# A change to a kernel

A Trainium2 kernel in raw Bass. Each change is traced through the code before it is run; then its result is given, and at the end why.

## The inputs

From the reference program:

~~~python
kernel_name = 'mk_vit_tower_d1_tok_img256_r4_304ad4'
~~~

The reference program's inputs, by name, type and shape:

~~~text
x: float32 [4, 64, 64, 64]
L0_tok_conv1_w: float32 [16, 64]
L0_tok_conv1_b: float32 [16]
L0_tok_bn_gamma: float32 [16]
L0_tok_bn_beta: float32 [16]
L0_tok_bn_mean: float32 [16]
L0_tok_bn_var: float32 [16]
L0_tok_conv2_w: float32 [9, 16]
L0_tok_conv2_b: float32 [9]
L0_attn_Wq: float32 [64, 64]
L0_attn_bq: float32 [64]
L0_attn_Wk: float32 [64, 64]
L0_attn_bk: float32 [64]
L0_attn_Wv: float32 [64, 64]
L0_attn_bv: float32 [64]
L0_ffn_router_w: float32 [32, 64]
L0_ffn_router_b: float32 [32]
L0_ffn_W1: float32 [32, 64, 16]
L0_ffn_b1: float32 [32, 16]
L0_ffn_W2: float32 [32, 16, 64]
L0_ffn_b2: float32 [32, 64]
~~~

## The kernel

This version passes the check below. Parts that the changes do not touch are left out, as marked.

~~~python
import numpy as np
# ... lines 2 to 7 stand in the diff
ALU = mybir.AluOpType
ACT = mybir.ActivationFunctionType
AX_X = mybir.AxisListType.X
ds = bass.ds
B, C, IMG, W = 4, 64, 64, 64
O, TAPS = 16, 9
D = W
HH = 2
TILES = IMG // HH
S = TILES * 128
QB = 1024
BT = QB // 128
NQ = S // QB
BLOCKS = B * NQ
E, H = 32, 16
FT = E * H // 128
RING = 4
SCALE = float(D) ** -0.5
EPS = 1e-5
BIG = 2.0 ** 100
# ... lines 28 to 35 stand in the diff
    for name, n in parts.items():
        out[name] = (at, at + n)
        at += n
    return out, at
ONCE_AT, ONCE_N = columns(ONCE)
KEPT_AT, KEPT_N = columns(KEPT)
SLOTS = {
# ... lines 43 to 56 left out
    15: ["fin", "g0", "g1"],
    16: ["nm0", "nm1"],
}
PRE = ("c1", "tap", "xt", "g", "nm")
# ... lines 61 to 80 stand in the diff
    def __init__(self, b, lo, hi, attend, post, pre, slots=SLOTS, before=None):
        self.b, self.lo, self.hi = b, lo, hi
        self.attend, self.post, self.pre = attend, post, pre
        self.slots = {g: [n for n in names if (pre if n.startswith(PRE) else post)]
                      for g, names in slots.items()}
        order = [n for g in sorted(self.slots) for n in self.slots[g]]
        self.bank, self.nth, self.high = {}, {}, {}
# ... lines 88 to 106 left out
    def filled(self, name, qb):
        return self.fills_before(name, qb) + 1
    def highs(self, name, qb, part=0):
        return self.highs_before(name, qb) + (part + 1)
    def block(self, qb):
# ... lines 112 to 123 stand in the diff
    out = []
    for s in spec:
        out.append(Body(*s, before=out[-1] if out else None))
# ... lines 127 to 133 stand in the diff
            return ctx.enter_context(nc.sbuf_tensor(name, shape, dt))
        def sem(name):
            return ctx.enter_context(nc.semaphore(name))
        xin = sb("xin", [128, 2, TILES + 2, W])
        hres = sb("hres", [128, 2 * TILES, D])
# ... lines 139 to 141 left out
        xn_block = sb("xn_block", [128, BT, D])
        keys = sb("keys", [128, 2, TILES, D])
        last_keys = sb("last_keys", [128, 2, D])
        keys_t = sb("keys_t", [128, 2, S], F32R)
        g_high = sb("g_high", [128, S], F32R)
        g_low = sb("g_low", [128, S], F32R)
        probs = sb("probs", [128, RING, QB])
        z_sb = sb("z_sb", [128, 512])
        h2 = sb("h2", [128, BT, D])
        y_block = sb("y_block", [128, BT, D])
        y_t = sb("y_t", [128, QB], F32R)
        logits = sb("logits", [128, BT, E])
        pick = sb("pick", [128, BT, E])
        onehot = sb("onehot", [128, BT, E])
        onehot_t = sb("onehot_t", [128, QB], F32R)
        hidden = sb("hidden", [128, FT, QB])
        o2_sb = sb("o2_sb", [128, 512])
        out_sb = sb("out_sb", [128, BT, D])
        centred = sb("centred", [128, BT, D])
        squares = sb("squares", [128, BT, D])
# ... lines 162 to 168 stand in the diff
        neg_max = sb("neg_max", [128, TILES])
        diag = sb("diag", [128, 2, 4, 128])
        w = sb("w", [128, KEPT_N])
        conv2_w = sb("conv2_w", [128, TAPS * 128], F32R)
        w1_high = sb("w1_high", [128, E * H], F32R)
        w1_low = sb("w1_low", [128, E * H], F32R)
        mask_w = sb("mask_w", [128, E * H], F32R)
        router_w = sb("router_w", [128, E, 2], F32R)
        wv_w = sb("wv_w", [128, 130])
        wqk = sb("wqk", [64, 2, 128])
# ... lines 179 to 186 stand in the diff
        ident = keep["ident"]
        w2 = keep["w2"].rearrange("p (f d) -> p f d", f=FT)
# ... lines 189 to 205 stand in the diff
        y_ready, onehot_ready = sem("y_ready"), sem("onehot_ready")
        out_ready, out_stored, out_sb_free = sem("out_ready"), sem("out_stored"), sem("out_sb_free")
        flag_ready = sem("flag_ready")
        g_tile_ready = sem("g_tile_ready")
        max_scores_ready, max_scores_read = sem("max_scores_ready"), sem("max_scores_read")
        diag_ready, shifted_ready = sem("diag_ready"), sem("shifted_ready")
        shifted_high_ready, shifted_split = sem("shifted_high_ready"), sem("shifted_split")
        block = ctx.enter_context(nc.Block())
        def by_parity(cols):
            return cols.rearrange("p (t a q) -> p t a q", a=2, q=128)
        def each_block(eng, body, run):
            if body.hi - body.lo == 1:
                run(body.lo)
            else:
                with eng.Fori(body.lo, body.hi) as qb:
# ... lines 221 to 232 stand in the diff
                sp.wait_ge(out_ready, body.posts(qb))
                for half in range(HH):
                    rows = out.rearrange("b (c h q t) w -> b q h c (t w)", c=C, h=HH, q=NQ)
                    sp.dma_start(rows[ds(img, 1), ds(row, 1), half, :, :].rearrange("b q c n -> (b q c) n"),
                                 out_sb[half * C:(half + 1) * C, :, :].rearrange("c t w -> c (t w)")
                                 ).then_inc(out_stored, 16)
# ... lines 239 to 292 stand in the diff
                    if name == "pz0":
                        pe.wait_ge(z_copied, body.posts(qb))
                    for j in range(2):
                        jj = 2 * int(name[2:]) + j
                        last = nc.tensor.matmul(bank[:, j * 130:(j + 1) * 130], z_sb[:, jj * 128:(jj + 1) * 128],
                                                wv_w[:, :], start=True, stop=True)
                elif name.startswith(("yt", "xt")):
                    src = y_block if name[0] == "y" else xn_block
# ... lines 301 to 307 stand in the diff
                elif name.startswith("g"):
                    c = int(name[1:])
                    xt = other(full, "xt")
                    pe.wait_ge(drained[body.bank[xt]], body.filled(xt, turn))
                    cols = keys_t[:, par, ds(qb * QB + c * 512, 512)]
                    nc.tensor.matmul(bank[:, :], a_high[:, :], cols, start=True, stop=False)
                    last = nc.tensor.matmul(bank[:, :], a_low[:, :], cols, start=False, stop=True)
                elif name.startswith("nm"):
                    c = int(name[2:])
                    pe.wait_ge(high_ready, body.highs(other(full, f"g{c}"), turn))
                    last = nc.tensor.matmul(bank[:, :], ones[:, :], g_square[:, c, :], start=True, stop=True)
                elif name == "lg":
                    pe.wait_ge(drained[body.bank["yt"]], body.filled("yt", qb))
# ... lines 321 to 338 left out
                elif name == "o2":
                    for f in range(FT):
                        for c in range(2):
                            pe.wait_ge(drained[body.bank[f"hid{2 * f + c}"]], body.filled(f"hid{2 * f + c}", qb))
                            nc.tensor.matmul(bank[64 * c:64 * c + 64, :], w2[:, f, :],
                                             hidden[:, f, c * 512:(c + 1) * 512], start=(f == 0), stop=False)
                    for c in range(2):
                        last = nc.tensor.matmul(bank[64 * c:64 * c + 64, :], keep["b2"],
                                                onehot_t[:, c * 512:(c + 1) * 512].bitcast(F32),
                                                start=False, stop=True)
                else:
                    pe.wait_ge(drained[body.bank["o2"]], body.filled("o2", qb))
                    for j in range(4):
# ... lines 352 to 395 stand in the diff
                        for part in range(4):
                            before = (r + 16 * b) * 8 + (4 * u + part - 1)
                            if later(before):
                                pe.wait_ge(max_scores_read, before)
                            for c in range(2):
                                k0 = part * QB + c * 512
                                last = nc.tensor.matmul(scores[:, part % 2, c * 512:(c + 1) * 512],
                                                        g_tile[:, u, :], keys_t[:, b % 2, k0:k0 + 512],
                                                        start=True, stop=True)
                            last.then_inc(max_scores_ready, 1)
                def shift(r):
                    for u in range(2):
                        pe.wait_ge(diag_ready, (r + 4 * b) * 2 + (u + 1))
                        before = (r + 4 * b) * 2 + (u - 1)
                        if later(before):
                            pe.wait_ge(shifted_split, before)
                        cols = keys_t[:, b % 2, ds(r * QB + u * 512, 512)]
                        nc.tensor.matmul(banks[u][:, :], a_high[:, :], cols, start=True, stop=False)
                        nc.tensor.matmul(banks[u][:, :], a_low[:, :], cols, start=False, stop=False)
# ... lines 415 to 422 stand in the diff
                shift(0)
                with pe.Fori(1, NQ) as r:
# ... lines 425 to 454 stand in the diff
        def _(act):
# ... lines 456 to 463 stand in the diff
                    nc.scalar.activation(conv1_full[64:128, :], bank[64:128, :], ACT.Relu, bias=bn[64:128, 1:2],
                                         scale=bn[64:128, 0:1]).then_inc(drained[k], 1)
                elif name.startswith(("yt", "xt")):
                    act.wait_ge(filled[k], body.filled(full, turn))
                    dst = by_parity(y_t[0:64, :] if name[0] == "y" else keys_t[0:64, par, ds(qb * QB, QB)])
                    for odd in range(2):
                        nc.scalar.copy(dst[:, :, odd, :], bank[64 * odd:64 * odd + 64, :].rearrange(
                            "p (t q) -> p t q", q=128)).then_inc(high_ready, 1)
                elif name.startswith("g"):
                    act.wait_ge(filled[k], body.filled(full, turn))
                    c = int(name[1:])
                    nc.scalar.activation(g_square[:, c, :], bank[:, :], ACT.Square)
                    nc.scalar.copy(g_high[:, ds(qb * QB + c * 512, 512)], bank[:, :]).then_inc(high_ready, 1)
                elif name.startswith("ot"):
                    act.wait_ge(filled[k], body.filled(full, turn))
                    c = int(name[2:])
                    nc.scalar.copy(onehot_t[0:E, c * 512:(c + 1) * 512], bank[0:E, :]).then_inc(drained[k], 1)
                elif name.startswith("hid"):
                    act.wait_ge(filled[k], body.filled(full, turn))
# ... lines 483 to 498 stand in the diff
                def tile(r, first_tile):
                    for u in range(2):
                        if not first_tile:
                            act.wait_ge(max_scores_ready, (r + 16 * b) * 8 + (4 * u - 4))
                        nc.scalar.copy(g_tile[:, u, :], g_high[:, ds((r * 2 + u) * 128, 128)]
                                       ).then_inc(g_tile_ready, 1)
                def shift(r):
                    for u in range(2):
                        act.wait_ge(shifted_ready, (r + 4 * b) * 2 + (u + 1))
                        nc.scalar.copy(g_high[:, ds(r * QB + u * 512, 512)], banks[u][:, :]
                                       ).then_inc(shifted_high_ready, 1)
                act.drain()
                tile(0, True)
                with act.Fori(1, TILES // 2) as r:
                    tile(r, False)
                with act.Fori(0, NQ) as r:
                    shift(r)
                act.drain()
            def shift_if_needed(b):
# ... lines 518 to 537 stand in the diff
        @block.vector
        def _(dve):
            V = nc.vector
            def settle():
                dve.drain()
# ... lines 543 to 557 left out
            def normalise(src):
                V.reduce_sum(total, src, AX_X)
                settle()
                V.scalar_tensor_tensor(centred[:, :, :], wide(total, D), -1.0 / D, src, ALU.mult, ALU.add)
                settle()
                V.tensor_tensor(squares[:, :, :], centred[:, :, :], centred[:, :, :], ALU.mult)
                settle()
                V.reduce_sum(total, squares[:, :, :], AX_X)
                settle()
                V.tensor_scalar(var, total, 1.0 / D, EPS, ALU.mult, ALU.add)
                settle()
                rsqrt(rstd, var, scratch)
            def write_normalised(dst):
                return V.tensor_tensor(dst[:, :, 1:D], centred[:, :, 1:D], wide(rstd, D - 1), ALU.mult)
# ... lines 572 to 608 stand in the diff
                    for odd in range(2):
                        dve.wait_ge(high_ready, body.highs(full, turn, odd))
                        last = V.tensor_tensor(low[:, :, odd, :], bank[64 * odd:64 * odd + 64, :].rearrange(
                            "p (t q) -> p t q", q=128), high[:, :, odd, :].bitcast(F32), ALU.subtract)
                    last.then_inc(drained[k], 1)
                elif name.startswith("g"):
                    cols = ds(qb * QB + int(name[1:]) * 512, 512)
                    dve.wait_ge(high_ready, body.highs(full, turn))
                    V.tensor_tensor(g_low[:, cols], bank[:, :], g_high[:, cols].bitcast(F32),
# ... lines 618 to 624 stand in the diff
                    both = bank[:, 0:260].rearrange("p (j a w) -> p j a w", j=2, a=2)
                    rs = stat[:, 4, :].rearrange("p (a j) -> p j a", a=2)[:, 2 * n:2 * n + 2, :]
                    V.reciprocal(rs, both[:, :, :, D])
                    settle()
                    rows = h2[:, :, :].rearrange("p (a j) w -> p j a w", a=2)[:, 2 * n:2 * n + 2]
                    V.tensor_tensor(rows, both[:, :, :, 0:D], wide(rs, D), ALU.mult).then_inc(drained[k], 1)
                    if n:
# ... lines 632 to 635 left out
                        write_normalised(y_block).then_inc(y_ready, 1)
# ... lines 637 to 653 left out
                elif name == "o2":
                    dve.wait_ge(filled[k], body.filled(full, turn))
                    V.tensor_copy(o2_sb[:, :], bank[:, :]).then_inc(drained[k], 1)
                elif name == "fin":
                    dve.wait_ge(filled[k], body.filled(full, turn))
                    dve.wait_ge(out_sb_free, body.posts(qb))
                    both = bank[:, :].rearrange("p (j a w) -> p j a w", j=4, a=2)
                    for a in range(2):
                        tiles = slice(4 * a, 4 * a + 4)
                        last = V.scalar_tensor_tensor(out_sb[:, tiles, :], both[:, :, a, :], 0.0, h2[:, tiles, :],
                                                      ALU.max, ALU.add)
                    last.then_inc(drained[k], 1)
                    settle()
# ... lines 667 to 675 stand in the diff
                def tile(r):
                    for u in range(2):
                        for part in range(4):
                            dve.wait_ge(max_scores_ready, (r + 16 * b) * 8 + (4 * u + part + 1))
                            V.reduce_max(max4[:, u, part:part + 1], scores[:, part % 2, :],
                                         AX_X).then_inc(max_scores_read, 1)
                        settle()
                        V.tensor_reduce(neg_max[:, ds(r * 2 + u, 1)], max4[:, u, :], AX_X, ALU.max, negate=True)
                def shift(r):
                    for u in range(2):
                        if later((r + 4 * b) * 2 + (u - 1)):
                            dve.wait_ge(shifted_ready, (r + 4 * b) * 2 + (u - 1))
                        V.tensor_tensor(diag[:, u, :, :], ident.unsqueeze(1).broadcast_to([128, 4, 128]),
                                        wide(neg_max[:, ds((r * 2 + u) * 4, 4)], 128), ALU.mult
                                        ).then_inc(diag_ready, 1)
                    for u in range(2):
                        cols = ds(r * QB + u * 512, 512)
                        dve.wait_ge(shifted_high_ready, (r + 4 * b) * 2 + (u + 1))
                        V.tensor_tensor(g_low[:, cols], banks[u][:, :], g_high[:, cols].bitcast(F32),
                                        ALU.subtract).then_inc(shifted_split, 1)
                with dve.Fori(0, TILES // 2) as r:
                    tile(r)
                settle()
# ... lines 699 to 710 stand in the diff
                with dve.Else():
# ... lines 712 to 742 stand in the diff
            settle()
            rsqrt(bn[:, 3:4], bn[:, 2:3], bn[:, 4:5])
            V.tensor_tensor(bn[:, 0:1], bn[:, 3:4], keep["bn"][:, 2:3], ALU.mult)
# ... lines 746 to 760 stand in the diff
def _pack(parts, at, n):
    buf = np.zeros((128, n), np.float32)
    for name, a in parts.items():
        lo, hi = at[name]
        buf[:a.shape[0], lo:hi] = a.reshape(a.shape[0], -1)
    return buf
def _less_row0(w, bias):
    main, base = np.array(w), np.zeros_like(w)
# ... lines 769 to 778 left out
    rm, rs = _less_row0(np.ascontiguousarray(a["L0_ffn_router_w"].T), a["L0_ffn_router_b"])
    w1 = np.ascontiguousarray(a["L0_ffn_W1"].transpose(1, 0, 2)).reshape(D, E * H)
    w1m, w1s = _less_row0(w1, a["L0_ffn_b1"].reshape(-1))
# ... lines 782 to 789 left out
    order = [4, 0, 1, 2, 3, 5, 6, 7, 8]
    w2c = np.zeros((4, HH, O, TAPS, HH, C), np.float32)
# ... lines 792 to 795 left out
    mask = np.full((E, E, H), -BIG, np.float32)
    mask[np.arange(E), np.arange(E)] = 0.0
# ... lines 798 to 800 left out
    once = _pack(dict(w2c=w2c.reshape(128, -1), w1m=twice(w1m, 0), w1b=twice(w1s, 0),
                      mask=mask.reshape(E, E * H), rm=twice(rm, 0), rb=twice(rs, 0),
                      wvm=value_diag(vm, 1.0), wvb=value_diag(vs, 0.0),
                      wqm=twice(qm.T, 1), wqb=twice(qs.T, 1), wkm=twice(km.T, 1), wkb=twice(ks.T, 1)),
                 ONCE_AT, ONCE_N)
# ... lines 806 to 817 left out
~~~

## The check

Each version is built for the chip and then run in the instruction-level simulator with its race detector on. The run must end, and the outputs must be finite and agree with the reference within bounds. A version can fail by a data race, a semaphore race, a deadlock, NaN or inf, wrong values, a read of memory that it has not written, or a refusal by the build. The simulator fills memory that was never written with NaN and refuses most reads of bytes that still belong to an earlier tile.

## Change 1, to the kernel above

~~~diff
--- before.py
+++ after.py
@@ -2,6 +2,7 @@
 import concourse.bass as bass
 from concourse import mybir
 from contextlib import ExitStack
+from typing import NamedTuple
 F32 = mybir.dt.float32
 F32R = mybir.dt.float32r
 I32 = mybir.dt.int32
@@ -28,8 +29,8 @@
 RSQRT_SEED = float(0x5F3759DF)
 SAFE_SCORE = 60.0
 NORM_LIMIT = 2 * SAFE_SCORE ** 2 / (SCALE ** 2 * (D + 1))
-ONCE = dict(w2c=TAPS * 128, w1m=E * H, w1b=E * H, mask=E * H, rm=E, rb=E, wvm=130, wvb=130,
-            wqm=128, wqb=128, wkm=128, wkb=128)
+ONCE = dict(w2c=TAPS * 128, wqm=128, wqb=128, wkm=128, wkb=128,
+            w1m=E * H, w1b=E * H, mask=E * H, rm=E, rb=E, wvm=130, wvb=130)
 KEPT = dict(ident=128, w1c=128, w2=FT * D, b2=D, desc=E, bn=5, b2c=TAPS, e0=128)
 def columns(parts):
     at, out = 0, {}
@@ -61,20 +62,21 @@
 SPLIT = ("yt", "xt", "g")
 NBANK = 3
 def opening_slots():
-    tail = {1: ["xt"], 4: ["g0", "g1"], 7: ["nm0", "nm1"]}
-    order = []
-    for i in range(NQ):
-        order.append(f"c1+{i}")
-        for t in range(TAPS):
-            if i:
-                order += [f"{n}+{i - 1}" for n in tail.get(t, [])]
-            order.append(f"tap{t}+{i}")
-    order += [f"{n}+{NQ - 1}" for t in sorted(tail) for n in tail[t]]
-    return {0: order}
+    taps = [[f"tap{t}@{i}" for t in range(TAPS)] for i in range(NQ + 1)]
+    def query_side(i):
+        return [f"g0@{i}", f"g1@{i}"], [f"nm0@{i}", f"nm1@{i}"]
+    g, nm = query_side(0)
+    slots = {-1: ["c1@0", *taps[0], "c1@1", *taps[1][:2], "xt@0", taps[1][2], *g, taps[1][3], *nm]}
+    for i in range(1, NQ + 1):
+        g, nm = query_side(i - 1) if i > 1 else ([], [])
+        s = (i - 1) * BT // 2
+        slots[s] = taps[i][2:5] if i > 1 else taps[i][4:5]
+        slots[s + 1] = g + taps[i][5:6]
+        slots[s + 2] = taps[i][6:7] + nm + taps[i][7:8]
+        slots[s + 3] = taps[i][8:] + ([f"c1@{i + 1}", *taps[i + 1][:2], f"xt@{i}"] if i < NQ else [])
+    return slots
 def base(name):
-    return name.split("+")[0]
-def ahead(name):
-    return int(name.split("+")[1]) if "+" in name else 0
+    return name.split("@")[0]
 def other(name, stage):
     return stage + name[len(base(name)):]
 class Body:
@@ -112,12 +114,20 @@
         return qb + NQ * self.b
     def posts(self, qb):
         return self.block(qb)
-    def pres(self, qb):
-        return self.block(qb) + (NQ + 1)
+    def prepares(self, name, qb):
+        if "@" in name:
+            i = int(name.split("@")[1])
+            return i // NQ, i % NQ, i + 1
+        return self.b + 1, qb, self.block(qb) + (NQ + 1)
+class Way(NamedTuple):
+    scores_ready: object
+    probs_ready: object
+    pv_done: object
 def later(count):
     return not isinstance(count, int) or count > 0
 def bodies():
-    spec = [(-1, 0, 1, False, False, True, opening_slots()), (0, 0, 1, True, False, True)]
+    end = {0: [f"{name}@{NQ}" for name in ("xt", "g0", "g1", "nm0", "nm1")]}
+    spec = [(0, 0, 1, True, False, True, opening_slots()), (0, 0, 1, False, False, True, end)]
     for b in range(B):
         spec.append((b, 1 if b == 0 else 0, NQ, True, True, b < B - 1))
     spec.append((B, 0, 1, False, True, False))
@@ -127,7 +137,7 @@
     return out
 def vit_block_kernel(nc, x, once, kept, out):
     plan = bodies()
-    opening, first, *rest = plan
+    opening, opening_end, *rest = plan
     epilogue = rest.pop()
     with ExitStack() as ctx:
         def sb(name, shape, dt=F32):
@@ -162,7 +172,7 @@
         stat = sb("stat", [128, 8, BT])
         g_square = sb("g_square", [128, 2, 512], F32R)
         ones = sb("ones", [128, 128], F32R)
-        norm_max = sb("norm_max", [128, 2 * NQ])
+        norm_max = sb("norm_max", [128, 2, 2 * NQ])
         flag = sb("flag", [128, 1], I32)
         g_tile = sb("g_tile", [128, 2, 128], F32R)
         max4 = sb("max4", [128, 2, 4])
@@ -179,8 +189,8 @@
         a_high = sb("a_high", [128, 128], F32R)
         a_low = sb("a_low", [128, 128], F32R)
         bn = sb("bn", [128, 8])
-        w1_f = centred[:, :, :].rearrange("p t d -> p (t d)")
-        router_f = squares[:, 0, 0:E]
+        w1_f = h2[:, :, :].rearrange("p t d -> p (t d)")
+        router_f = pick[:, 0, :]
         staged = hidden[:, :, :].rearrange("p f n -> p (f n)")[:, 0:ONCE_N]
         load = {n: staged[:, a:z] for n, (a, z) in ONCE_AT.items()}
         keep = {n: w[:, a:z] for n, (a, z) in KEPT_AT.items()}
@@ -189,17 +199,18 @@
         scores = ctx.enter_context(nc.psum_tensor("scores", [128, 2, QB], F32))
         z_ps = ctx.enter_context(nc.psum_tensor("z_ps", [128, 512], F32))
         banks = [ctx.enter_context(nc.psum_tensor(f"bank{k}", [128, 512], F32)) for k in range(NBANK)]
-        kept_loaded, once_loaded = sem("kept_loaded"), sem("once_loaded")
+        kept_loaded, once_loaded, once_rest_loaded = sem("kept_loaded"), sem("once_loaded"), sem("once_rest_loaded")
+        x_first_loaded = sem("x_first_loaded")
         x_loaded = [sem("x_loaded0"), sem("x_loaded1")]
         qk_weights_ready, a_written, a_high_ready = sem("qk_weights_ready"), sem("a_written"), sem("a_high_ready")
         bn_ready, weights_ready = sem("bn_ready"), sem("weights_ready")
+        constants_ready, pool_weights_ready = sem("constants_ready"), sem("pool_weights_ready")
         weights_high_ready = sem("weights_high_ready")
         filled = [sem(f"filled{k}") for k in range(NBANK)]
         drained = [sem(f"drained{k}") for k in range(NBANK)]
         high_ready = sem("high_ready")
-        scores_ready = sem("scores_ready")
-        probs_ready = sem("probs_ready")
-        pv_done = sem("pv_done")
+        usual = Way(sem("scores_ready"), sem("probs_ready"), sem("pv_done"))
+        again = Way(sem("scores_ready_again"), sem("probs_ready_again"), sem("pv_done_again"))
         z_copied = sem("z_copied")
         conv1_low_ready = sem("conv1_low_ready")
         xn_ready, keys_ready, last_keys_ready = sem("xn_ready"), sem("keys_ready"), sem("last_keys_ready")
@@ -221,12 +232,12 @@
                     run(qb)
         @block.sync
         def _(sp):
-            def load_image(b):
+            def load_image(b, lo, hi, loaded):
                 for half in range(HH):
-                    r0 = 1 - half
-                    i0 = half * (TILES - 1)
-                    sp.dma_start(xin[half * C:(half + 1) * C, b % 2, r0:r0 + TILES + 1, :],
-                                 x[b, :, i0:i0 + TILES + 1, :]).then_inc(x_loaded[b % 2], 16)
+                    r0, r1 = max(lo, 1 - half), min(hi, TILES + 2 - half)
+                    i0 = half * TILES + r0 - 1
+                    sp.dma_start(xin[half * C:(half + 1) * C, b % 2, r0:r1, :],
+                                 x[b, :, i0:i0 + r1 - r0, :]).then_inc(loaded, 16)
             def store_block(body, qb):
                 img = (qb + (NQ - 1)) // NQ + (body.b - 1)
                 row = (qb + (NQ - 1)) % NQ
@@ -239,54 +250,86 @@
                 sp.wait_ge(out_stored, body.posts(qb) * 32)
                 sp.sem_inc(out_sb_free, 1)
             sp.sem_inc(out_sb_free, 1)
-            sp.dma_start(staged, once).then_inc(once_loaded, 16)
+            early = ONCE_AT["wkb"][1]
             sp.dma_start(w[:, :], kept).then_inc(kept_loaded, 16)
-            load_image(0)
-            load_image(1)
+            load_image(0, 0, BT + 2, x_first_loaded)
+            sp.dma_start(staged[:, 0:early], once[:, 0:early]).then_inc(once_loaded, 16)
+            load_image(0, BT + 2, TILES + 2, x_loaded[0])
+            sp.dma_start(staged[:, early:], once[:, early:]).then_inc(once_rest_loaded, 16)
+            load_image(1, 0, TILES + 2, x_loaded[1])
             for body in rest:
                 if 1 <= body.b and body.b + 1 < B:
                     sp.wait_ge(xn_ready, NQ * body.b)
-                    load_image(body.b + 1)
+                    load_image(body.b + 1, 0, TILES + 2, x_loaded[(body.b + 1) % 2])
                 each_block(sp, body, lambda qb: store_block(body, qb))
             store_block(epilogue, 0)
             sp.wait_ge(out_stored, 32 * BLOCKS)
         @block.gpsimd
         def _(pool):
-            def copy_keys(body, qb):
-                pool.wait_ge(xn_ready, body.pres(qb))
-                nc.gpsimd.tensor_copy(keys[:, (body.b + 1) % 2, ds(qb * BT, BT), :],
+            P = nc.gpsimd
+            P.memset(xn_block[:, :, 0:1], 1.0)
+            P.memset(y_block[:, :, 0:1], 1.0)
+            P.memset(ones[:, :].bitcast(F32), 1.0)
+            pool.drain()
+            P.engine_nop().then_inc(constants_ready, 1)
+            P.memset(onehot_t[:, :].bitcast(F32), 0.0)
+            pool.wait_ge(once_rest_loaded, 16)
+            P.tensor_tensor(wv_w[:, :], load["wvm"], load["wvb"], ALU.subtract)
+            P.tensor_tensor(router_f, load["rm"], load["rb"], ALU.subtract)
+            P.tensor_tensor(w1_f, load["w1m"], load["w1b"], ALU.subtract)
+            pool.drain()
+            P.tensor_copy(router_w[:, :, 0], router_f)
+            P.tensor_copy(w1_high[:, :], w1_f)
+            P.tensor_copy(mask_w[:, :], load["mask"])
+            pool.drain()
+            P.tensor_tensor(router_w[:, :, 1], router_f, router_w[:, :, 0].bitcast(F32), ALU.subtract)
+            P.tensor_tensor(w1_low[:, :], w1_f, w1_high[:, :].bitcast(F32), ALU.subtract)
+            pool.drain()
+            P.engine_nop().then_inc(pool_weights_ready, 1)
+            def copy_keys(body, name, turn):
+                img, qb, count = body.prepares(name, turn)
+                pool.wait_ge(xn_ready, count)
+                nc.gpsimd.tensor_copy(keys[:, img % 2, ds(qb * BT, BT), :],
                                       xn_block[:, :, :]).then_inc(keys_ready, 1)
             def copy_last_keys(b):
                 if b:
-                    pool.wait_ge(pv_done, NQ * TILES * b)
+                    pool.wait_ge(usual.pv_done, NQ * TILES * b)
                 nc.gpsimd.tensor_copy(last_keys[:, :, :], keys[:, b % 2, TILES - 2:, :]).then_inc(last_keys_ready, 1)
             for i in range(NQ):
-                copy_keys(opening, i)
+                copy_keys(opening, f"xt@{i}", 0)
             pool.wait_ge(keys_ready, NQ)
             copy_last_keys(0)
-            for body in [first, *rest]:
+            copy_keys(opening, f"xt@{NQ}", 0)
+            for body in rest:
                 if body.b and body.b < B:
                     copy_last_keys(body.b)
                 if body.pre:
-                    each_block(pool, body, lambda qb: copy_keys(body, qb))
+                    each_block(pool, body, lambda qb: copy_keys(body, "xt", qb))
         @block.tensor
         def _(pe):
             def fill(body, full, turn):
                 k = body.bank[full]
                 bank = banks[k]
-                par = (body.b + 1) % 2
-                name, qb = base(full), turn + ahead(full)
+                name, qb = base(full), turn
+                if name.startswith(PRE):
+                    img, qb, prepared = body.prepares(full, turn)
+                    par = img % 2
                 before = body.fills_before(full, turn)
                 if later(before):
                     pe.wait_ge(drained[k], before)
                 if name == "c1":
-                    pe.wait_ge(x_loaded[par], 32 * ((body.b + 1) // 2 + 1))
+                    if full == "c1@0":
+                        pe.wait_ge(x_first_loaded, 32)
+                    else:
+                        pe.wait_ge(x_loaded[par], 32 * (img // 2 + 1))
                     last = nc.tensor.matmul(bank[:, :], keep["w1c"], xin[:, par, ds(qb * BT + 1, BT), :],
                                             start=True, stop=True)
                 elif name.startswith("tap"):
                     t = int(name[3:])
+                    if full == "tap0@0":
+                        pe.wait_ge(weights_ready, 1)
                     if t == 0:
-                        pe.wait_ge(conv1_low_ready, body.pres(qb))
+                        pe.wait_ge(conv1_low_ready, prepared)
                     last = nc.tensor.matmul(bank[:, :], conv2_w[:, t * 128:(t + 1) * 128], conv1_split[:, :],
                                             start=True, stop=True)
                 elif name.startswith("pz"):
@@ -301,7 +344,7 @@
                     if name == "yt":
                         pe.wait_ge(y_ready, body.posts(qb))
                     else:
-                        pe.wait_ge(xn_ready, body.pres(qb))
+                        pe.wait_ge(xn_ready, prepared)
                     for j in range(BT // 2):
                         last = nc.tensor.transpose(bank[:, j * 128:(j + 1) * 128],
                                                    src[:, 2 * j:2 * j + 2, :].rearrange("p a d -> p (a d)"), ident)
@@ -352,44 +395,60 @@
                         last = nc.tensor.transpose(bank[:, j * 128:(j + 1) * 128],
                                                    o2_sb[:, j * 128:(j + 1) * 128], ident)
                 last.then_inc(filled[k], 1)
-            def score(body, kt, qb):
-                par = body.b % 2
-                before = body.block(qb) * TILES + (kt - 1)
+            def score(way, b, kt, qb, block):
+                before = block * TILES + (kt - 1)
                 if later(before):
-                    pe.wait_ge(probs_ready, before)
-                lhs = keys_t[:, par, kt * 128:(kt + 1) * 128]
+                    pe.wait_ge(way.probs_ready, before)
+                lhs = keys_t[:, b % 2, kt * 128:(kt + 1) * 128]
                 for c in range(2):
                     cols = ds(qb * QB + c * 512, 512)
                     dst = scores[:, kt % 2, c * 512:(c + 1) * 512]
                     nc.tensor.matmul(dst, lhs, g_high[:, cols], start=True, stop=False)
                     last = nc.tensor.matmul(dst, lhs, g_low[:, cols], start=False, stop=True)
-                last.then_inc(scores_ready, 1)
-            def weigh(block, keys_of_tile, kt):
+                last.then_inc(way.scores_ready, 1)
+            def weigh(way, keys_of_tile, kt, block):
                 if kt == 0 and later(block):
                     pe.wait_ge(z_copied, block)
-                pe.wait_ge(probs_ready, block * TILES + (kt + 1))
+                pe.wait_ge(way.probs_ready, block * TILES + (kt + 1))
                 for c in range(2):
                     last = nc.tensor.matmul(z_ps[64 * c:64 * c + 64, :], keys_of_tile,
                                             probs[:, kt % RING, c * 512:(c + 1) * 512],
                                             start=(kt == 0), stop=(kt == TILES - 1))
-                last.then_inc(pv_done, 1)
+                last.then_inc(way.pv_done, 1)
             def run(body, qb):
+                par = body.b % 2
+                for name in body.slots.get(-1, []):
+                    fill(body, name, qb)
+                if body is opening:
+                    for name in ("g0@0", "g1@0"):
+                        pe.wait_ge(drained[body.bank[name]], body.filled(name, qb))
                 for g in range(TILES // 2):
                     if body.attend:
-                        score(body, 2 * g, qb)
-                        score(body, 2 * g + 1, qb)
+                        if body is opening and g * 2 % BT == 0:
+                            name = f"xt@{g * 2 // BT}"
+                            pe.wait_ge(drained[body.bank[name]], body.filled(name, qb))
+                        score(usual, body.b, 2 * g, qb, body.block(qb))
+                        score(usual, body.b, 2 * g + 1, qb, body.block(qb))
                     if g == 0 and body.post:
                         pe.wait_ge(last_keys_ready, (body.block(qb) + (NQ - 1)) // NQ)
                         for u in range(2):
-                            weigh(body.block(qb) - 1, last_keys[:, u, :], TILES - 2 + u)
+                            weigh(usual, last_keys[:, u, :], TILES - 2 + u, body.block(qb) - 1)
                     for name in body.slots.get(g, []):
                         fill(body, name, qb)
                     if body.attend and g:
+                        if body is opening and (2 * g - 2) % BT == 0:
+                            pe.wait_ge(keys_ready, (2 * g - 2) // BT + 1)
                         for kt in (2 * g - 2, 2 * g - 1):
-                            weigh(body.block(qb), keys[:, body.b % 2, kt, :], kt)
+                            weigh(usual, keys[:, par, kt, :], kt, body.block(qb))
                 for name in body.slots.get(TILES // 2, []):
                     fill(body, name, qb)
-            def find_max(b):
+            def attend_again():
+                for kt in range(TILES):
+                    score(again, 0, kt, 0, 0)
+                    if 0 < kt < TILES - 1:
+                        weigh(again, keys[:, 0, kt - 1, :], kt - 1, 0)
+                pe.wait_ge(again.probs_ready, TILES)
+            def find_max(b, after):
                 def tile(r):
                     for u in range(2):
                         pe.wait_ge(g_tile_ready, (r + 16 * b) * 2 + (u + 1))
@@ -415,8 +474,9 @@
                         nc.tensor.matmul(banks[u][:, :], keep["e0"],
                                          diag[:, u, :, :].rearrange("p j n -> p (j n)"),
                                          start=False, stop=True).then_inc(shifted_ready, 1)
-                if b:
-                    pe.wait_ge(probs_ready, TILES * NQ * b)
+                for k in range(NBANK):
+                    pe.wait_ge(drained[k], after.start[k])
+                pe.wait_ge(usual.probs_ready, max(TILES * NQ * b, TILES))
                 tile(0)
                 with pe.Fori(1, TILES // 2) as r:
                     tile(r)
@@ -425,30 +485,27 @@
                     shift(r)
                 pe.wait_ge(max_scores_read, 128 * (b + 1))
                 pe.wait_ge(shifted_split, 8 * (b + 1))
-            def shift_if_needed(b):
+            def shift_if_needed(b, after):
                 pe.wait_ge(flag_ready, b + 1)
                 with pe.If(pe.value_load(flag[0:1, 0:1], min_val=0, max_val=1)):
-                    find_max(b)
+                    find_max(b, after)
+                    if b == 0:
+                        attend_again()
                 with pe.Else():
                     pe.sem_inc(max_scores_ready, 4 * TILES)
                     pe.sem_inc(shifted_ready, S // 512)
             pe.wait_ge(qk_weights_ready, 1)
-            nc.tensor.matmul(banks[0][:, 0:128], wqk[:, 0, :], wqk[:, 1, :], start=True, stop=True).then_inc(a_written, 1)
+            nc.tensor.matmul(z_ps[:, 0:128], wqk[:, 0, :], wqk[:, 1, :], start=True, stop=True).then_inc(a_written, 1)
             pe.wait_ge(kept_loaded, 16)
-            pe.wait_ge(weights_ready, 1)
-            def prepared(body):
-                done = body.start
-                for k in range(NBANK):
-                    pe.wait_ge(drained[k], done[k])
-                pe.wait_ge(keys_ready, NQ * (body.b + 1))
             run(opening, 0)
-            prepared(first)
-            shift_if_needed(0)
-            run(first, 0)
-            for body in rest:
-                if body.b:
-                    prepared(body)
-                    shift_if_needed(body.b)
+            shift_if_needed(0, opening_end)
+            run(opening_end, 0)
+            for body, before in zip(rest, [opening_end, *rest]):
+                if 0 < body.b < B:
+                    for name in ("xt", "g0", "g1"):
+                        pe.wait_ge(drained[before.bank[name]], before.filled(name, NQ - 1))
+                    pe.wait_ge(keys_ready, NQ * (body.b + 1))
+                    shift_if_needed(body.b, body)
                 each_block(pe, body, lambda qb: run(body, qb))
             run(epilogue, 0)
         @block.scalar
@@ -456,8 +513,10 @@
             def drain(body, full, turn):
                 k = body.bank[full]
                 bank = banks[k]
-                par = (body.b + 1) % 2
-                name, qb = base(full), turn + ahead(full)
+                name, qb = base(full), turn
+                if name.startswith(PRE):
+                    img, qb, prepared = body.prepares(full, turn)
+                    par = img % 2
                 if name == "c1":
                     act.wait_ge(filled[k], body.filled(full, turn))
                     nc.scalar.activation(conv1_split[:, :], bank[:, :], ACT.Relu, bias=bn[:, 1:2], scale=bn[:, 0:1])
@@ -483,16 +542,18 @@
                     f, c = divmod(int(name[3:]), 2)
                     nc.scalar.activation(hidden[:, f, c * 512:(c + 1) * 512], bank[:, :],
                                          ACT.Relu).then_inc(drained[k], 1)
+            def exponentiate(way, kt, block):
+                n = block * TILES
+                act.wait_ge(way.scores_ready, n + (kt + 1))
+                if later(n + (kt + 1 - RING)):
+                    act.wait_ge(way.pv_done, n + (kt + 1 - RING))
+                nc.scalar.activation(probs[:, kt % RING, :], scores[:, kt % 2, :], ACT.Exp,
+                                     scale=SCALE).then_inc(way.probs_ready, 1)
             def run(body, qb):
-                for g in range(TILES // 2 + 1):
-                    if body.attend and g < TILES // 2:
+                for g in range(-1, TILES // 2 + 1):
+                    if body.attend and 0 <= g < TILES // 2:
                         for kt in (2 * g, 2 * g + 1):
-                            n = body.block(qb) * TILES
-                            act.wait_ge(scores_ready, n + (kt + 1))
-                            if later(n + (kt + 1 - RING)):
-                                act.wait_ge(pv_done, n + (kt + 1 - RING))
-                            nc.scalar.activation(probs[:, kt % RING, :], scores[:, kt % 2, :], ACT.Exp,
-                                                 scale=SCALE).then_inc(probs_ready, 1)
+                            exponentiate(usual, kt, body.block(qb))
                     for name in body.slots.get(g, []):
                         drain(body, name, qb)
             def find_max(b):
@@ -518,20 +579,23 @@
                 act.wait_ge(flag_ready, b + 1)
                 with act.If(act.value_load(flag[0:1, 0:1], min_val=0, max_val=1)):
                     find_max(b)
+                    if b == 0:
+                        act.wait_ge(usual.pv_done, TILES - 2)
+                        for kt in range(TILES):
+                            exponentiate(again, kt, 0)
                 with act.Else():
                     act.sem_inc(g_tile_ready, TILES)
                     act.sem_inc(shifted_high_ready, S // 512)
             act.wait_ge(once_loaded, 16)
-            nc.scalar.copy(mask_w[:, :], load["mask"])
             nc.scalar.copy(conv2_w[:, :], load["w2c"]).then_inc(weights_high_ready, 1)
             act.wait_ge(a_written, 1)
-            nc.scalar.copy(a_high[:, :], banks[0][:, 0:128]).then_inc(a_high_ready, 1)
+            nc.scalar.copy(a_high[:, :], z_ps[:, 0:128]).then_inc(a_high_ready, 1)
             act.wait_ge(bn_ready, 1)
             run(opening, 0)
             shift_if_needed(0)
-            run(first, 0)
+            run(opening_end, 0)
             for body in rest:
-                if body.b:
+                if 0 < body.b < B:
                     shift_if_needed(body.b)
                 each_block(act, body, lambda qb: run(body, qb))
             run(epilogue, 0)
@@ -572,37 +636,45 @@
             def residual(body, qb):
                 slot = qb + (NQ * (body.b % 2) + 2 * NQ - 1)
                 return hres[:, ds(slot % (2 * NQ) * BT, BT), :]
+            def layernorm(block, prepared):
+                settle()
+                normalise(block)
+                if later(prepared - 1):
+                    dve.wait_ge(keys_ready, prepared - 1)
+                write_normalised(xn_block).then_inc(xn_ready, 1)
             def drain(body, full, turn):
                 k = body.bank[full]
                 bank = banks[k]
-                par = (body.b + 1) % 2
-                name, qb = base(full), turn + ahead(full)
-                mine = hres[:, ds(qb * BT + par * TILES, BT), :]
+                name, qb = base(full), turn
+                if name.startswith(PRE):
+                    img, qb, prepared = body.prepares(full, turn)
+                    par = img % 2
                 if name == "c1":
                     dve.wait_ge(drained[k], body.filled(full, turn))
                     V.tensor_tensor(conv1_split[64:128, :], conv1_full[64:128, :],
                                     conv1_split[64:128, :].bitcast(F32), ALU.subtract).then_inc(conv1_low_ready, 1)
+                    if body is opening and prepared > 1:
+                        layernorm(hres[:, (prepared - 2) * BT:(prepared - 1) * BT, :], prepared - 1)
                 elif name.startswith("tap"):
                     t = int(name[3:])
+                    mine = hres[:, ds(qb * BT + par * TILES, BT), :]
                     dh, dw = divmod([4, 0, 1, 2, 3, 5, 6, 7, 8][t], 3)
                     lo, hi = max(0, 1 - dw), min(W, W + 1 - dw)
                     flt = bank[:, :].rearrange("p (r w) -> p r w", w=W)[:, :, lo:hi]
                     pix = xin[:, par, ds(qb * BT + dh, BT), lo + dw - 1:hi + dw - 1]
                     dst = mine if t == 0 else tap_product[:, t % 2, :, lo:hi]
-                    if t == 0:
-                        dve.wait_ge(x_loaded[par], 32 * ((body.b + 1) // 2 + 1))
+                    if full == "tap0@0":
+                        dve.wait_ge(x_first_loaded, 32)
+                    elif t == 0:
+                        dve.wait_ge(x_loaded[par], 32 * (img // 2 + 1))
                     dve.wait_ge(filled[k], body.filled(full, turn))
                     V.scalar_tensor_tensor(dst, flt, keep["b2c"][:, t:t + 1], pix, ALU.add,
                                            ALU.mult).then_inc(drained[k], 1)
                     settle()
                     if t:
                         V.tensor_tensor(mine[:, :, lo:hi], mine[:, :, lo:hi], dst, ALU.add)
-                    if t == TAPS - 1:
-                        settle()
-                        normalise(mine)
-                        if later(body.pres(qb) - 1):
-                            dve.wait_ge(keys_ready, body.pres(qb) - 1)
-                        write_normalised(xn_block).then_inc(xn_ready, 1)
+                    if t == TAPS - 1 and (body is not opening or prepared == NQ + 1):
+                        layernorm(mine, prepared)
                 elif name.startswith(("yt", "xt")):
                     high, low = (by_parity(y_t[r, :] if name[0] == "y" else keys_t[r, par, ds(qb * QB, QB)])
                                  for r in (slice(0, 64), slice(64, 128)))
@@ -618,7 +690,10 @@
                                     ALU.subtract).then_inc(drained[k], 1)
                 elif name.startswith("nm"):
                     dve.wait_ge(filled[k], body.filled(full, turn))
-                    V.reduce_max(norm_max[:, ds(qb * 2 + int(name[2:]), 1)], bank[:, :], AX_X).then_inc(drained[k], 1)
+                    V.reduce_max(norm_max[:, par, ds(qb * 2 + int(name[2:]), 1)], bank[:, :],
+                                 AX_X).then_inc(drained[k], 1)
+                    if full == f"nm1@{NQ - 1}":
+                        raise_flag(0)
                 elif name.startswith("pz"):
                     n = int(name[2:])
                     dve.wait_ge(filled[k], body.filled(full, turn))
@@ -667,9 +742,9 @@
                     V.engine_nop().then_inc(out_ready, 1)
             def run(body, qb):
                 if body.post:
-                    dve.wait_ge(pv_done, body.posts(qb) * TILES)
+                    dve.wait_ge(usual.pv_done, body.posts(qb) * TILES)
                     V.tensor_copy(z_sb[:, :], z_ps[:, :]).then_inc(z_copied, 1)
-                for g in range(TILES // 2 + 1):
+                for g in range(-1, TILES // 2 + 1):
                     for name in body.slots.get(g, []):
                         drain(body, name, qb)
             def find_max(b):
@@ -699,12 +774,15 @@
                 shift(0)
                 with dve.Fori(1, NQ) as r:
                     shift(r)
+            def raise_flag(b):
+                worst = stat[:, 6, 0:1]
+                settle()
+                V.reduce_max(worst, norm_max[:, b % 2, :], AX_X)
+                settle()
+                V.tensor_scalar(flag[:, :], worst, NORM_LIMIT, None, ALU.is_gt).then_inc(flag_ready, 1)
             def shift_if_needed(b):
-                worst = stat[:, 6, 0:1]
-                settle()
-                V.reduce_max(worst, norm_max[:, :], AX_X)
-                settle()
-                V.tensor_scalar(flag[:, :], worst, NORM_LIMIT, None, ALU.is_gt).then_inc(flag_ready, 1)
+                if b:
+                    raise_flag(b)
                 dve.wait_ge(flag_ready, b + 1)
                 with dve.If(dve.value_load(flag[0:1, 0:1], min_val=0, max_val=1)):
                     find_max(b)
@@ -712,31 +790,9 @@
                     dve.sem_inc(max_scores_read, 4 * TILES)
                     dve.sem_inc(diag_ready, S // 512)
                     dve.sem_inc(shifted_split, S // 512)
-            V.memset(onehot_t[:, :].bitcast(F32), 0.0)
-            V.memset(ones[:, :].bitcast(F32), 1.0)
-            V.memset(xn_block[:, :, 0:1], 1.0)
-            V.memset(y_block[:, :, 0:1], 1.0)
             for par in range(2):
                 V.memset(xin[0:64, par, 0:1, :], 0.0)
                 V.memset(xin[64:128, par, TILES + 1:TILES + 2, :], 0.0)
-            dve.wait_ge(once_loaded, 16)
-            V.tensor_tensor(wqk[:, 0, :], load["wqm"][0:64], load["wqb"][0:64], ALU.subtract)
-            V.tensor_tensor(wqk[:, 1, :], load["wkm"][0:64], load["wkb"][0:64],
-                            ALU.subtract).then_inc(qk_weights_ready, 1)
-            settle()
-            V.tensor_tensor(wv_w[:, :], load["wvm"], load["wvb"], ALU.subtract)
-            V.tensor_tensor(router_f, load["rm"], load["rb"], ALU.subtract)
-            V.tensor_tensor(w1_f, load["w1m"], load["w1b"], ALU.subtract)
-            settle()
-            V.tensor_copy(router_w[:, :, 0], router_f)
-            V.tensor_copy(w1_high[:, :], w1_f)
-            settle()
-            V.tensor_tensor(router_w[:, :, 1], router_f, router_w[:, :, 0].bitcast(F32), ALU.subtract)
-            V.tensor_tensor(w1_low[:, :], w1_f, w1_high[:, :].bitcast(F32), ALU.subtract)
-            dve.wait_ge(weights_high_ready, 1)
-            for p in (32, 96):
-                rows = slice(p, p + 32)
-                V.tensor_tensor(conv2_w[rows, :], load["w2c"][rows], conv2_w[rows, :].bitcast(F32), ALU.subtract)
             dve.wait_ge(kept_loaded, 16)
             V.tensor_scalar(bn[:, 2:3], keep["bn"][:, 4:5], EPS, None, ALU.add)
             V.tensor_tensor(bn[:, 5:6], keep["bn"][:, 0:1], keep["bn"][:, 1:2], ALU.subtract)
@@ -746,15 +802,25 @@
             settle()
             V.scalar_tensor_tensor(bn[:, 1:2], bn[:, 5:6], bn[:, 0:1], keep["bn"][:, 3:4], ALU.mult,
                                    ALU.add).then_inc(bn_ready, 1)
+            dve.wait_ge(once_loaded, 16)
+            V.tensor_tensor(wqk[:, 0, :], load["wqm"][0:64], load["wqb"][0:64], ALU.subtract)
+            V.tensor_tensor(wqk[:, 1, :], load["wkm"][0:64], load["wkb"][0:64],
+                            ALU.subtract).then_inc(qk_weights_ready, 1)
+            dve.wait_ge(weights_high_ready, 1)
+            for p in (32, 96):
+                rows = slice(p, p + 32)
+                V.tensor_tensor(conv2_w[rows, :], load["w2c"][rows], conv2_w[rows, :].bitcast(F32), ALU.subtract)
             dve.wait_ge(a_high_ready, 1)
-            V.tensor_tensor(a_low[:, :], banks[0][:, 0:128], a_high[:, :].bitcast(F32), ALU.subtract)
+            V.tensor_tensor(a_low[:, :], z_ps[:, 0:128], a_high[:, :].bitcast(F32), ALU.subtract)
             settle()
             V.engine_nop().then_inc(weights_ready, 1)
+            dve.wait_ge(constants_ready, 1)
             run(opening, 0)
             shift_if_needed(0)
-            run(first, 0)
+            run(opening_end, 0)
+            dve.wait_ge(pool_weights_ready, 1)
             for body in rest:
-                if body.b:
+                if 0 < body.b < B:
                     shift_if_needed(body.b)
                 each_block(dve, body, lambda qb: run(body, qb))
             run(epilogue, 0)
~~~

### Trace

1. The hunks in order.
   - Import of `NamedTuple`. `ONCE` reordered.
   - `opening_slots` now uses `@i` names, groups -1 to 15 and blocks 0 to 4.
   - `prepares` replaces `pres`; `Way` triples of semaphores; `bodies()` starts with an attending opening plus `opening_end`.
   - `norm_max` gains a parity axis. `w1_f` moves to `h2`, `router_f` to `pick`.
   - New semaphores for the split loads, the Pool constants and the second attention pass.
   - SP loads image 0 and `once` in two parts each.
   - Pool takes over the memsets and weight splits.
   - PE: `a` goes to `z_ps`, block 0 is attended inside the opening, `attend_again`, new waits before `shift_if_needed`.
   - ACT: `exponentiate`, second pass.
   - DVE: delayed `layernorm`, `raise_flag`, setup reordered.

2. Loads. `load_image(0, 0, 10, x_first_loaded)`: half 0 has r0=1, r1=10, i0=0; half 1 has r0=0, r1=10, i0=31. The second part: half 0 rows 10..33 from image row 9 (24 rows); half 1 rows 10..32 from row 41 (23 rows, ending at 63). Together these are the old 33 rows per half. `c1@0` reads rows 1..8 and its taps rows 0..9, all in the first part. `c1@1` waits `x_loaded[0]` for 32 and PE already waited for `x_first_loaded`. The two edge rows come from DVE memsets, and a `settle()` comes before any DVE read. Image 2 waits 64 on `x_loaded[0]`. Counts agree.

3. `early = ONCE_AT["wkb"][1]` = 1152 + 512 = 1664. `w2c` and the four q/k pieces lie below it, and their readers wait `once_loaded`. The other six lie above it and only Pool reads them, after `once_rest_loaded`. `_pack` places by name, so reordering is harmless.

4. Does Pool's work in `h2` and `pick` meet another user? Each is 512 and 32 columns, which fit. DVE first writes `h2` at `pz` in `rest`, behind `dve.wait_ge(pool_weights_ready, 1)`. PE's first read of `wv_w` waits `z_copied`, which DVE raises after that wait. `hidden`, which aliases `staged`, is written by ACT after that chain too. The Trainium skill's GPSIMD page warns that consecutive Pool instructions do not order the Q7 cores; here every dependent pair has `pool.drain()` between, and each stays in its own partitions. `ones` and the column-0 constants precede `constants_ready`, and DVE waits for it before the opening; PE reaches `nm` or `xt` only after DVE drains or `xn_ready`.

5. `a` in `z_ps`: PE writes, ACT copies after `a_written`, DVE subtracts after `a_high_ready`, then settles and raises `weights_ready`. PE waits that at `tap0@0`, long before `weigh` writes `z_ps` at g=1. ACT and DVE reads do not overlap. The bank conflict suspicion closes.

6. Opening order. Group -1: c1@0, taps 0..8, c1@1, tap0,1@1, xt@0, tap2@1, g@0, tap3@1, nm@0. Groups 0..3 hold the rest of block 1, then c1@2, tap0,1@2, xt@1. xt@2 stands in group 7, xt@3 in 11, block 4's last tap in 15. Each tap appears once.
   `layernorm` for block 0 runs at c1@1 (prepared 2), after `conv1_low_ready` is raised, so PE's next tap is not held by a cycle. Can it overwrite `xn_block` under a transpose? At c1@2, DVE has already drained xt@0 and waits `keys_ready` 1. At c1@4 it writes block 3 after xt@2; at tap8@4 prepared is 5, xt@3 is drained and `keys_ready` 4 is awaited. Safe.

7. Attention in the opening. PE waits g0@0 and g1@0 drained, then xt@0..3 at g=0,4,8,12; those fills lie in groups -1,3,7,11. `weigh` waits `keys_ready` 1 at g=1, 2 at g=5, 4 at g=13. Pool needs xn_ready 4, from c1@4 in group 11, before that. ACT at g=2 needs `pv_done` 1, which PE gives at g=1 after fills whose drains DVE and ACT perform in groups up to 1. No cycle. New g columns are 1024 onwards while scores read 0..1023.

8. Does `rest[0]` read `g_low` of block 3 before DVE ends it, now that `prepared()` is gone? `opening_end` makes five fills on three banks, each behind `drained[k]` of the previous use. The bank names stand in left-out lines, yet any reuse of three banks after g@3 covers those drains. `g@4` writes columns 0..1023 again, but only after its own matmul, which PE completes after block 0's scores, as the Trainium skill's TensorE page gives matmuls in program order.

9. Flag path. `raise_flag(0)` runs at nm1@3, with all eight columns of parity 0 written; nm@4 writes parity 1. `raise_flag(1)` reads parity 1, filled by @4 and `rest[0]`.
   If taken: `find_max` waits `usual.probs_ready` 32 and the bank drains, then 128 and 8. `attend_again` scores 32 tiles and weighs 0..29; ACT waits `usual.pv_done` 30 before reusing `probs`, then `again.pv_done` up to 28. The last two tiles use `last_keys` with usual counts 31 and 32. On the chip, `start=True` at kt 0 overwrites any earlier sums. In the untaken branch the increments match 128, 8 and 32.

10. Counts after the opening. `usual.pv_done` is 30; `rest[0]` at qb=1 weighs two more, giving 32 as DVE's `posts` asks. ACT at its kt=0 needs 29, met. First score waits `probs_ready` 31. `last_keys_ready` needs (1+3)//4 = 1. For b=1 PE waits the fills at NQ-1 and `keys_ready` 8, which is 4 + 1 + 3. SP's wait of `xn_ready` 4 before image 2 follows image 0's last tap.

11. Names: `par` is unset for `yt`, but the conditional expression only evaluates it for `xt`. `norm_max` grows by 32 bytes. `prepared > 1` is evaluated only for the opening, where it is an int. `other("nm0@1", "g0")` gives `g0@1`. Pool touches no PSUM.

12. Forecast: no fault found on the printed lines. The riskiest new access is DVE overwriting `xn_block` during the opening; DVE's own earlier drain of the preceding `xt` and `dve.wait_ge(keys_ready, prepared - 1)` close it. Remaining doubt lies in the left-out bank counting of `Body` and in Pool writing rounded F32R tensors. A pass is expected.

Verdict before the run: it passes the check (chance of passing: 80 in 100).

### Result

The version passed the check.

## Why change 1 passed

A near version failed with a data race:

~~~text
RaceCondition: Serialization hazard (Pool instruction with Q7 core 4 writing SBUF partitions 64-79 then Pool instruction with Q7 core 0 writing SBUF partitions 64-79): the earlier instruction is Pool instruction #6 and engine Pool is only synchronized with Pool instructions through #4 when the current instruction issues; two Q7 cores both reading, or both writing, the same 16 SBUF partitions at the same time can corrupt data and hang the Pool engine (seen on trn2 hardware). Make the Pool engine wait for the earlier instruction's completion before it issues the current one.
Earlier instruction:
[cut]
~~~

From that version to this one:

~~~diff
--- before.py
+++ after.py
@@ -270,7 +270,4 @@
             P.memset(xn_block[:, :, 0:1], 1.0)
             P.memset(y_block[:, :, 0:1], 1.0)
-            for par in range(2):
-                P.memset(xin[0:64, par, 0:1, :], 0.0)
-                P.memset(xin[64:128, par, TILES + 1:TILES + 2, :], 0.0)
             P.memset(ones[:, :].bitcast(F32), 1.0)
             pool.drain()
@@ -794,4 +791,7 @@
                     dve.sem_inc(diag_ready, S // 512)
                     dve.sem_inc(shifted_split, S // 512)
+            for par in range(2):
+                V.memset(xin[0:64, par, 0:1, :], 0.0)
+                V.memset(xin[64:128, par, TILES + 1:TILES + 2, :], 0.0)
             dve.wait_ge(kept_loaded, 16)
             V.tensor_scalar(bn[:, 2:3], keep["bn"][:, 4:5], EPS, None, ALU.add)
~~~

The easiest place to break was the block that moves constant and weight setup to Pool, because its instructions run in groups with no wait for one another inside a group. What keeps it right is that every operand there starts at partition 0 and spans all 128: `P.memset(xn_block[:, :, 0:1], 1.0)`, `P.memset(y_block[:, :, 0:1], 1.0)`, `P.memset(ones[:, :].bitcast(F32), 1.0)`, and later the splits. Cores are counted from the operand's start partition, so partitions 64-79 stay with core 4 in all of them. Dependent groups are also parted by `pool.drain()`.

The near version put `P.memset(xin[64:128, par, TILES + 1:TILES + 2, :], 0.0)` among these with no wait. That operand starts at 64, so its core 0 takes partitions 64-79. The message names core 4, then core 0, both writing 64-79, with Pool synchronized only through #4 and the earlier instruction #6. Among the printed Pool operands only the `xin[64:128, ...]` memsets start at 64, so the later one is one of them; the earlier one, with core 4 on 64-79, is a full-height memset. The bytes differ; the shared 16 partitions are the fault. The rule deciding it comes from the message; the counting of cores is settled.

In the passing version those edge rows remain `V.memset` calls on the Vector engine, so no Pool setup operand starts at 64.

The trace in hindsight. The forecast was right. Step 4 came nearest to the cause: it cited the GPSIMD warning and found `pool.drain()` between dependent pairs. Its "each stays in its own partitions" did not count cores from each operand's start partition, and it did not test independent neighbours such as the first memsets, so the real hazard was closed only in part.

Step 1's "Pool takes over the memsets and weight splits" is too broad: the `xin` memsets and the `conv2_w` and `a_low` splits stay on the Vector engine. Step 3 is false in "The other six lie above it": seven do, `w1m`, `w1b`, `mask`, `rm`, `rb`, `wvm` and `wvb`.

Step 8 rested on bank names in left-out lines. The pass answers that doubt and step 12's about F32R writes by Pool for the check. Whether the run took the flagged path of step 9 is not shown, and the chip is not run.

To carry over. When setup work moves to Pool, compare the start partitions of neighbouring Pool instructions even if they touch different buffers: with different starts and no wait between them, two Q7 cores can write the same 16 partitions.
